# A change to a kernel

A Trainium2 kernel in raw Bass. Each change is traced through the code before it is run; then its result is given, and at the end why.

## The inputs

The reference program's inputs, by name, type and shape:

~~~text
L0_attn_x: float32 [2, 1024, 512]
L0_attn_log_decay: float32 [16]
L0_attn_Wq: float32 [512, 512]
L0_attn_Wk: float32 [512, 512]
L0_attn_Wv: float32 [512, 512]
L0_attn_Wo: float32 [512, 512]
L0_attn_Wg1: float32 [512, 32]
L0_attn_Wg2: float32 [32, 512]
L0_attn_norm_w: float32 [512]
L0_ffn_W1: float32 [2048, 512]
L0_ffn_W2: float32 [512, 2048]
L0_ffn_W3: float32 [2048, 512]
L1_attn_z: float32 [4, 512, 512]
L1_attn_W_bc: float32 [128, 512]
L1_attn_W_dt: float32 [512, 64]
L1_attn_b_dt: float32 [512]
L1_attn_A_log: float32 [512, 32]
L1_attn_D_param: float32 [512]
L1_ffn_w_gate_up: float32 [4096, 512]
L1_ffn_w_down: float32 [512, 2048]
~~~

## The kernel

This version passes the check below. Parts that the changes do not touch are left out, as marked.

~~~python
from contextlib import ExitStack
import concourse.bass as bass
from concourse import mybir
F32 = mybir.dt.float32
F32R = mybir.dt.float32r
BF16 = mybir.dt.bfloat16
I32 = mybir.dt.int32
ALU = mybir.AluOpType
ACT = mybir.ActivationFunctionType
P = 128
D = 512
KD = D // P
BATCH, SEQ = 2, 1024
TOK = BATCH * SEQ
TT = 512
# ... lines 16 to 18 left out
NH, HD = 16, 32
# ... lines 20 to 22 left out
NS = 32
# ... lines 24 to 36 left out
SLOTS = 3
# ... lines 38 to 40 left out
    def sb(self, name, shape, dt=F32):
        return self.ctx.enter_context(self.nc.sbuf_tensor(name, shape, dt))
    def ps(self, name, shape, dt=F32):
        return self.ctx.enter_context(self.nc.psum_tensor(name, shape, dt))
    def sem(self, name):
        return self.nc.alloc_semaphore(name)
# ... lines 47 to 52 left out
def attention_phase(nc, x, en, cn, w13b, w13x, x_dram, aw_d, ld_tok, ld_feat, ld_cols, wg1_d, wg2_d, nw_d, w2n, w2h):
    with ExitStack() as ctx:
        p = Prog(nc, ctx)
        const = p.sb("const", [P, CW])
        pre = p.sb("w_presplit_hi_lo", [P, SLOTS, 2, TT])
        early = pre[:, SLOTS - 1].rearrange("p a t -> p (a t)")
# ... lines 59 to 61 left out
        small = p.sb("attn_small", [P, NH + KD + KD + 1])
        ldt, ldf, nw = small[:, 0:NH], small[:, NH:NH + KD], small[:, NH + KD:NH + 2 * KD]
# ... lines 64 to 82 left out
        og, on = sig, sq
# ... lines 84 to 91 left out
        s_sm, s_early, s_const, s_aw = p.sem("attn_small_in"), p.sem("const_early_in"), p.sem("const_in"), [p.sem(f"attn_w{i}_in") for i in range(4)]
# ... lines 93 to 101 left out
        s_sc, s_pr = p.sem("scores_done"), p.sem("probs_ready")
# ... lines 103 to 105 left out
        s_bl, s_bs = ([p.sem(f"attn_presplit_{n}{b}") for b in range(SLOTS)] for n in ("in", "stored"))
        s_bh, s_bo = p.sem("attn_presplit_hi"), p.sem("attn_presplit_lo")
# ... lines 108 to 127 left out
        def by_dve(items):
            return sum(n in ("kT", "wo", "mb") for n in items)
        def taken(g):
            n = by_dve(ITEMS[:g + 1])
            return (s_dt, n) if by_dve(ITEMS[g:g + 1]) else (s_at, g + 1 - n)
# ... lines 133 to 155 left out
        with nc.Block() as block:
            @block.sync
            def _(sp):
# ... lines 159 to 186 left out
                def load_blocks(blocks):
                    for i in blocks:
                        if i >= SLOTS:
                            sp.wait_ge(s_bs[i % SLOTS], 16 * (i // SLOTS))
                        elif i == SLOTS - 1:
                            sp.wait_ge(s_dm, 1)
                        sp.dma_start(pre[:, i % SLOTS, 1], w13b[:, i // 2, i % 2]).then_inc(s_bl[i % SLOTS], 16)
                def store_blocks(blocks):
                    for i in blocks:
                        sp.wait_ge(s_bo, i + 1)
                        sp.dma_start(w13x[1, i // 2, :, :, i % 2], pre[:, i % SLOTS]).then_inc(s_bs[i % SLOTS], 16)
# ... lines 198 to 216 left out
                for b in range(SLOTS):
                    sp.wait_ge(s_bs[b], 16 * len(range(b, BLOCKS, SLOTS)))
            @block.tensor
            def _(pe):
                def body(rd):
# ... lines 222 to 251 left out
                    def sum_of_parts(name, parts):
                        out = bank(name)
                        pe.wait_ge(*rd.out(parts))
# ... lines 255 to 281 left out
                    def scores_of(c):
                        n = CPT * t + c
                        cs = slice(c * CH, (c + 1) * CH)
                        if not (rd.first and c == 0):
                            pe.wait_ge(s_pr, HPT * n)
# ... lines 287 to 312 left out
                    def from_chunk(c):
                        pe.wait_ge(s_pr, HPT * (CPT * t + c + 1))
# ... lines 315 to 379 left out
            def _(act):
                def weight_high(i):
                    act.wait_ge(s_aw[i], 16)
                    act.copy(aw_hi[:, i], raws[i % 2][:, :, :]).then_inc(s_wh, 1)
# ... lines 384 to 398 left out
                def body(rd):
# ... lines 400 to 404 left out
                    def blocks_high(blocks):
                        for i in blocks:
                            act.wait_ge(s_bl[i % SLOTS], 16 * (i // SLOTS + 1))
                            act.copy(pre[:, i % SLOTS, 0].bitcast(F32R), pre[:, i % SLOTS, 1]).then_inc(s_bh, 1)
# ... lines 409 to 435 left out
                    def high_of_normed():
                        act.wait_ge(s_pj, rd.base if rd.tail else rd.done("v", CPT - 1))
                        for k in range(KD):
                            act.wait_ge(s_on, KD * rd.prev + k + 2)
                            act.copy(onh[:, k], on[:, k]).then_inc(s_oh, 1)
# ... lines 441 to 448 left out
                    if not rd.first and not rd.tail:
                        act.wait_ge(s_pj, rd.base)
                        act.copy(xh[:, :, :], x[:, :, tok(t)]).then_inc(s_xh, 1)
                    if not rd.first:
                        blocks_high(beside_chunks(t))
                    if rd.first:
                        decays_of_features()
                        for k in range(KD):
                            act.wait_ge(s_x0[k], 16)
                            act.copy(xh[:, k], x[:, k, 0:TT]).then_inc(by_piece(k, s_xh, 1, p_xh)[0], 1)
                            act.wait_ge(s_w0[k], 16)
                            act.copy(aw_hi[:, 0, k], raws[0][:, k]).then_inc(by_piece(k, s_wh, 1, p_wh)[0], 1)
# ... lines 461 to 496 left out
                    act.copy(part[:, :], g1_ps).then_inc(s_g1, 1)
# ... lines 498 to 515 left out
            def _(pool):
                def blocks_low(blocks):
                    for i in blocks:
                        pool.wait_ge(s_bh, i + 1)
                        raw = pre[:, i % SLOTS, 1]
                        pool.tensor_tensor(raw.bitcast(F32R), raw, pre[:, i % SLOTS, 0], ALU.subtract).then_inc(s_bo, 1)
                def butterflies(j):
# ... lines 523 to 525 left out
                    for s in range(STAGES):
# ... lines 527 to 532 left out
                        pool.tensor_tensor(dst[:, :, 1], src[:, :, 0], src[:, :, 1], ALU.subtract).then_inc(s_bf, 1)
                for rd in ROUNDS[:NT]:
                    if not rd.first:
                        pool.wait_ge(s_xh, rd.t + 1)
                        for k in range(KD):
                            pool.tensor_tensor(xl[:, k], x[:, k, tok(rd.t)], xh[:, k].bitcast(F32),
                                               ALU.subtract).then_inc(s_xl, 1)
# ... lines 540 to 547 left out
            def _(dve):
# ... lines 549 to 554 left out
                for k in range(KD):
                    dve.wait_ge(*by_piece(k, s_xh, 1, p_xh))
                    dve.tensor_tensor(xl[:, k], x[:, k, 0:TT], xh[:, k].bitcast(F32), ALU.subtract)\
                       .then_inc(by_piece(k, s_xl, 1, p_xl)[0], 1)
                    dve.wait_ge(*by_piece(k, s_wh, 1, p_wh))
                    dve.tensor_tensor(aw_lo[:, 0, k], raws[0][:, k], aw_hi[:, 0, k].bitcast(F32), ALU.subtract)\
                       .then_inc(by_piece(k, s_wl, 1, p_wl)[0], 1)
                for i in range(1, 4):
                    dve.wait_ge(s_wh, i + 1)
                    dve.tensor_tensor(aw_lo[:, i], raws[i % 2][:, :, :], aw_hi[:, i].bitcast(F32), ALU.subtract).then_inc(s_wl, 1)
                dve.wait_ge(s_dexp, HPT * KD + KD + 2)
                dve.tensor_tensor(dmask[:, :, :, :].rearrange("p a b c -> p (a b) c"),
                                  dmask[:, :, :, :].rearrange("p a b c -> p (a b) c"),
                                  early[:, E_MASK:E_MASK + P].unsqueeze(1).to_broadcast([P, NH, CH]),
# ... lines 569 to 575 left out
                def body(rd):
# ... lines 577 to 583 left out
                    def centre_x():
                        dve.wait_ge(s_pj, rd.done("mb"))
                        for k in range(KD):
                            xt = x[:, k, tok(t - 2)]
                            dve.tensor_tensor(xt, xt, rd.bank("mb"), ALU.subtract)\
# ... lines 589 to 594 left out
                    def low_of_normed():
                        for k in range(KD):
                            dve.wait_ge(s_oh, KD * rd.prev + k + 1)
                            dve.tensor_tensor(onl[:, k], on[:, k], onh[:, k].bitcast(F32), ALU.subtract).then_inc(s_ol, 1)
# ... lines 599 to 611 left out
                    dve.tensor_tensor(qd[:, :, :].rearrange("p m (c i) -> p m c i", c=CPT),
                                      qT[:, :, :].rearrange("p m (c i) -> p m c i", c=CPT),
                                      qdec[:, :, :].unsqueeze(2).to_broadcast([P, KD, CPT, CH]),
# ... lines 615 to 617 left out
                    dve.tensor_tensor(st[:, :, :].rearrange("p m c -> p (m c)").bitcast(I32),
                                      st[:, :, :].rearrange("p m c -> p (m c)").bitcast(I32),
                                      live[:, t:t + 1].to_broadcast([P, KD * HD]),
# ... lines 621 to 637 left out
                    for c in range(CPT):
                        n = CPT * t + c
                        for j in range(HPT):
                            dve.wait_ge(s_sc, HPT * n + j + 1)
                            dve.tensor_tensor(pr[:, j], scores[:, j], dmask[:, j], ALU.mult).then_inc(s_pr, 1)
# ... lines 643 to 645 left out
                                                          in1=u_ps[:, m], op0=ALU.mult, op1=ALU.add)
                        mm.then_inc(s_st, 1)
                        dve.wait_ge(s_o, n + 1)
                        gated = sig[:, :, c * CH:(c + 1) * CH]
                        dve.scalar_tensor_tensor(out=gated, in0=gated, scalar=1.0, in1=o_ps[:, :, :],
                                                 op0=ALU.add, op1=ALU.mult).then_inc(s_og, 1)
                        dve.wait_ge(s_st, n + t + 2)
                for rd in ROUNDS:
                    body(rd)
QD = P // NS
QB = 32 // QD
JB = P // 32
SPO = JB * QB
# ... lines 659 to 664 stand in the diff
LAST_UNIT = 2 * NT * UNITS - 1
FIRST_TICK = -24
SCAN_TICK = 134
LAST_TICK = 2 * NT * PER_PASS + PIECES + 16
NORM_TILE = (2, 3, 0, 1, 0, 2, 3, 1, 0, 2, 1, 3, 2, 3)
NORM_TICK = (16, 28, 109, 205, 271, 301, 397, 460, 493, 526, 589, 658, 685, 781)
NORM_GAP = (0, 0, 0, 0, 0, 3, 0, 0, 3, 3, 3, 0, 3, 0)
NORM_SCRATCH = (1, 1, 0, 1, 1, 0, 1, 1, 0, 0, 1, 1, 0, 0)
PASSES_BEFORE_NORM = (0, 0, 1, 2, 2, 3, 4, 4, 5, 5, 6, 6, 7, 7)
NORM_WIDE = (2, 2, 2, 1, 1, 1, 1, 2, 1, 1, 1, 2, 2, 2)
NORM_BEFORE_FFN = (None, None, 0, 1, 4, 7, 9, 11)
NORM_AFTER_SCAN = NORM_BEFORE_FFN[NT:]
NORM_BEFORE_SCAN = (2, 3, 5, 6)
# ... lines 678 to 683 left out
PARTS_TICK = ((121, 139, 147, 155), (239, 247, 255, 263), (341, 349, 357, 365), (428, 436, 444, 452))
# ... lines 685 to 707 left out
PARTS_AT = at_tick_by_m(PARTS_TICK)
# ... lines 709 to 711 left out
PARTS_BEFORE_NORM = [sum(tick < b for row in PARTS_TICK for tick in row) for b in NORM_TICK]
EXP_TANH = "exp_and_others"
def down_at(tick):
    u, pos = divmod(tick, PIECES)
# ... lines 716 to 725 left out
def tile_of(o):
    return o // KD
def place(s):
    o, q = divmod(s, SPO)
    return o, q // JB, q % JB
def column(s):
    o, q = divmod(s, SPO)
    return (o % KD) * SPO + q
def carried(s):
    return tile_of(s // SPO) % TILES_PER_SEQ > 0
def keeps(s):
    return tile_of(s // SPO) % TILES_PER_SEQ < TILES_PER_SEQ - 1
def pairs_kept(s):
# ... lines 739 to 754 stand in the diff
        with ExitStack() as shared:
            q = Prog(nc, shared)
            soft_x = q.sb("soft_in_x_hi", [P, 2, KD, TT])
            delta_x = q.sb("delta_in_x_lo", [P, 2, KD, TT])
            sg = q.sb("silu_in_h_lo", [P, 4, TT])
        xh = p.sb("x_hi", [P, 2, KD, TT], F32R)
        xl = p.sb("x_lo", [P, 2, KD, TT], F32R)
        hl = p.sb("h_lo", [P, 4, TT], F32R)
        w13 = p.sb("w13", [P, W13, 2, 2, KD * P], F32R)
        w2 = p.sb("w2", [P, W2, 2, D], F32R)
# ... lines 765 to 772 stand in the diff
        wall = p.sb("w_rank_b_c", [P, KD, P])
        wdt = p.sb("w_dt", [RK, D])
        feat = p.sb("scan_feat", [P, 3 * KD])
        a = p.sb("a_neg", [P, KD * SPO])
# ... lines 777 to 787 stand in the diff
        eps = ones[:, P:P + 1]
        bdt, dskip, keep = feat[:, 0:KD], feat[:, KD:2 * KD], feat[:, 2 * KD:3 * KD]
        rbc = mean
        raw13 = [hc[:, 2 * b:2 * b + 2] for b in range(2)]
        raw2 = [hc[:, 4 + b] for b in range(2)]
        gate = p.ps("gate", [P, TT])
        up = p.ps("up", [P, TT])
        bank = p.ps("y_or_aux", [P, TT])
        da = p.ps("decay", [P, ND, TT])
        uu = p.ps("du_spread", [P, NU, TT])
        yb = p.ps("scan_y", [P, TT])
        s_const, s_a, s_cm, s_keep = (p.sem(n) for n in ("scan_const_in", "a_ready", "sum_weights_ready", "keep_ready"))
        s_g, s_u, s_th, s_sg, s_h, s_hh, s_hl, s_y, s_bank = (p.sem(n) for n in (
            "gate_done", "up_done", "tanh_done", "silu_done", "h_done", "h_hi", "h_lo", "y_done", "bank_taken"))
        s_raw13 = [p.sem(f"raw13_in{b}") for b in range(2)]
        s_raw2 = [p.sem(f"raw2_in{b}") for b in range(2)]
        s_hi13, s_lo13, s_hi2, s_lo2 = (p.sem(n) for n in ("w13_hi", "w13_lo", "w2_hi", "w2_lo"))
        s_st13 = [p.sem(f"w13_stored{b}") for b in range(W13)]
        s_st2 = [p.sem(f"w2_stored{b}") for b in range(W2)]
        s_in13 = [p.sem(f"w13_in{b}") for b in range(W13)]
        s_in2 = [p.sem(f"w2_in{b}") for b in range(W2)]
        s_bl, s_bh, s_bo, s_bs = (p.sem(f"presplit_{n}") for n in ("in", "hi", "lo", "stored"))
        s_m, s_c, s_q, s_v, s_r, s_x, s_xh, s_xl, s_out = (p.sem(f"norm_{n}") for n in (
            "mean", "centred", "squares", "var", "rstd", "x", "x_hi", "x_lo", "out"))
# ... lines 812 to 822 stand in the diff
            return divmod(unit // UNITS, NT)
        def squares_of(e):
            return soft_x[:, NORM_SCRATCH[e]]
        def soft_of(t):
            return soft_x[:, t % 2]
        def delta_of(t):
            return delta_x[:, t % 2]
        with nc.Block() as block:
            @block.sync
            def _(sp):
                def constants():
                    for place_, source in ((sel[:, :, :], sel_d), (ysel[:, :, :], ysel_d), (bsel[:, :], bsel_d),
                                           (wall[:, :, :], wall_d), (wdt[:, :], wdt_d), (feat[:, 0:2 * KD], fp_d),
# ... lines 836 to 848 left out
                def w2_store(idx):
                    sp.wait_ge(s_lo2, idx + 1)
                    sp.dma_start(w2x[0, idx], w2[:, idx % W2].bitcast(F32)).then_inc(s_st2[idx % W2], 16)
                def split_stored(sems, ring, idx):
                    layer, c = divmod(idx // NC // NT * NC + idx % NC, NC)
                    if not layer and idx < 2 * NC:
                        sp.wait_ge(sems[c % ring], 16 * (c // ring + 1))
                    if idx - ring < NC:
                        sp.wait_ge(sems[idx % ring], 16 * ((idx - ring) // ring + 1))
                    return layer, c
                def w13_load(idx):
                    sp.wait_ge(s_u, idx - W13 + 1)
                    layer, c = split_stored(s_st13, W13, idx)
                    sp.dma_start(w13[:, idx % W13].bitcast(F32), w13x[layer, c]).then_inc(s_in13[idx % W13], 16)
                def w2_load(idx):
                    sp.wait_ge(s_y, KD * (idx // HC - 1))
                    layer, c = split_stored(s_st2, W2, idx)
                    if layer:
                        sp.wait_ge(s_bs, 16 * NC)
                    sp.dma_start(w2[:, idx % W2].bitcast(F32), w2x[layer, c]).then_inc(s_in2[idx % W2], 16)
# ... lines 869 to 882 stand in the diff
                    sp.dma_start(parts_d[n], parts[:, :, :]).then_inc(s_wr, 16)
                    sp.wait_ge(s_ds, 16 * (n + 1))
# ... lines 885 to 894 stand in the diff
                    if s >= NR:
                        sp.wait_ge(s_da, s - NR + 2)
                    rows = delta_d[o, r * QD:(r + 1) * QD, j:j + 2].rearrange("d j t -> d (j t)")
                    sp.dma_start(dring[:, s % NR:s % NR + 2].rearrange("p j t -> p (j t)"),
                                 rows.unsqueeze(0).to_broadcast([NS, QD, 2 * TT])).then_inc(s_dr[pair % (NR // 2)], 16)
                def tile_out(e):
                    t = NORM_TILE[e]
                    for k in range(KD):
                        sp.wait_ge(s_x, KD * e + k + 1)
                        sp.dma_start(out[:, k, tok(t)], x[:, k, tok(t)]).then_inc(s_out, 16)
                raw13_load(0)
                raw13_load(1)
                raw2_load(0)
                raw2_load(1)
                constants()
                for tick in range(FIRST_TICK, LAST_TICK):
                    unit, pos = divmod(tick, PIECES)
                    if (tick + 20) % 6 == 0 and 2 <= (tick + 20) // 6 < NC:
                        raw13_load((tick + 20) // 6)
                    if (tick + 8) % 6 == 0 and 0 <= (tick + 8) // 6 < NC:
                        w13_store((tick + 8) // 6)
                    if (tick - 4) % 6 == 0 and 0 <= (tick - 4) // 6 < NC:
                        w2_store((tick - 4) // 6)
                    if (tick + 7) % 6 == 0 and 2 <= (tick + 7) // 6 < NC:
                        raw2_load((tick + 7) // 6)
                    if (tick + 11) % 6 == 0 and NC <= (tick + 11) // 6 < CHUNKS:
                        w13_load((tick + 11) // 6)
                    if pos < HC and NC <= HC * unit + pos < CHUNKS:
                        w2_load(HC * unit + pos)
                    if tick - 6 in PRE_AT:
                        pre_store(PRE_AT[tick - 6])
                    if tick in PRE_AT:
# ... lines 927 to 932 stand in the diff
                            stack_load(PARTS_AT[tick - 8][1])
                    s = tick - SCAN_TICK
# ... lines 935 to 940 stand in the diff
                    if step == 18 and 2 <= o + 1 < NO:
                        stack_load(o + 1)
                    for e in NORM_AT_END:
                        if tick == SCALE_TICK_END[e]:
                            tile_out(e)
                sp.wait_ge(s_out, 16 * NT * KD)
            @block.tensor
            def _(pe):
                def gate_up(unit, i, half):
                    c, branch, k = i // 4, i // 2 % 2, i % 2 * 2 + half
                    idx = HC * unit + c
                    f = unit // UNITS
# ... lines 953 to 985 left out
                def ffn(tick, half):
                    unit, pos = divmod(tick, PIECES)
                    if down_at(tick):
                        down(*down_at(tick), half)
                    elif pos % 3 != 2 and 0 <= unit <= LAST_UNIT:
                        gate_up(unit, pos - pos // 3, half)
                def mean_parts(e):
# ... lines 993 to 996 left out
                    if e in NORM_AFTER_SCAN:
                        pe.wait_ge(s_yo, KD * (t + 1))
# ... lines 999 to 1024 left out
                def states_of(t, i):
                    pe.wait_ge(s_bank, TURN["states", (t, i)])
                    r = slice(RK + i * NS, RK + (i + 1) * NS)
# ... lines 1028 to 1031 left out
                def bank_turn(tick, half):
                    if tick in MEAN_PARTS_AT and half == 0:
                        mean_parts(MEAN_PARTS_AT[tick])
                    if tick in MEAN_AT and half == (NORM_GAP[MEAN_AT[tick]] == 0):
                        mean_of(MEAN_AT[tick])
                    if tick in VAR_PARTS_AT and half == 0:
                        var_parts(VAR_PARTS_AT[tick])
                    if tick in VAR_AT and half == (NORM_GAP[VAR_AT[tick]] == 0):
                        var_of(VAR_AT[tick])
                    if tick in RANK_AT:
                        rank_of(RANK_AT[tick], half)
                    if tick in STATES_AT and half == 0:
                        states_of(*STATES_AT[tick])
                    if tick in DT_AT and half == 0:
# ... lines 1046 to 1066 stand in the diff
                    o, r, _ = place(s)
                    pe.wait_ge(s_hc, s + JB)
                    if r == 0 and o >= 1:
                        pe.wait_ge(s_yo, o)
                    for j in range(JB):
                        mm = pe.matmul(yb[j * 32:(j + 1) * 32, :], ysel[:, r, :], hc[:, (s + j) % NC_],
                                       start=(r == 0), stop=(r == QB - 1), skip_group_check=True,
                                       tile_position=(0, j * 32))
# ... lines 1075 to 1087 stand in the diff
                    if s >= LAG and (s - LAG) % JB == JB - 1 and s - LAG < STEPS:
                        sum_states((s - LAG) // JB)
                    ffn(tick, 1)
            @block.scalar
            def _(act):
                def a_neg():
                    act.wait_ge(s_const, 112)
                    act.activation(a[:, :], a[:, :], ACT.Exp).then_inc(s_a, 1)
                    act.wait_ge(s_a, 1)
                    act.mul(a[:, :], a[:, :], -1.0).then_inc(s_a, 1)
                def w13_high(idx):
                    act.wait_ge(s_raw13[idx % 2], 16 * (idx // 2 + 1))
                    if idx >= W13:
                        act.wait_ge(s_u, idx - W13 + 1)
                        act.wait_ge(s_st13[idx % W13], 16 * (idx // W13))
                    act.copy(w13[:, idx % W13, 0], raw13[idx % 2]).then_inc(s_hi13, 1)
                def w2_high(idx):
                    act.wait_ge(s_raw2[idx % 2], 16 * (idx // 2 + 1))
                    if idx >= W2:
                        act.wait_ge(s_y, KD * (idx // HC - 1))
                        act.wait_ge(s_st2[idx % W2], 16 * (idx // W2))
                    act.copy(w2[:, idx % W2, 0], raw2[idx % 2]).then_inc(s_hi2, 1)
                def pre_high(i):
# ... lines 1111 to 1117 stand in the diff
                        act.wait_ge(s_y, KD * (idx // HC - 1))
                    act.activation(sg[:, idx % 4], gate[:, :], ACT.Tanh, scale=0.5).then_inc(s_th, 1)
                def h_high(idx):
                    act.wait_ge(s_h, idx + 1)
                    act.copy(hh[:, idx % 4], sg[:, idx % 4]).then_inc(s_hh, 1)
                def mean_parts(e):
                    act.wait_ge(s_mp, e + 1)
                    if e:
                        act.wait_ge(s_x, KD * e)
                    act.mul(mean[:, :], bank[:, :], HD / D).then_inc(s_bank, 1)
                def mean_copy(e):
                    act.wait_ge(s_m, e + 1)
                    act.copy(mean[:, :], bank[:, :]).then_inc(s_bank, 1)
                def var_parts(e):
                    act.wait_ge(s_vp, e + 1)
                    act.mul(rstd[:, :], bank[:, :], HD / D).then_inc(s_bank, 1)
                def inverse_root(e):
                    act.preload_act_table_set(LOG_EXP)
                    act.wait_ge(s_v, e + 1)
                    act.activation(rstd[:, :], bank[:, :], ACT.Ln, bias=eps).then_inc(s_bank, 1)
                    act.wait_ge(s_bank, TURN["var", e] + 1)
                    act.activation(rstd[:, :], rstd[:, :], ACT.Exp, scale=-0.5).then_inc(s_r, 1)
                    act.preload_act_table_set(EXP_TANH)
                def square(e, k):
                    act.wait_ge(s_c, KD * e + k + 1)
                    if k == 0 and e:
# ... lines 1144 to 1149 stand in the diff
                        act.wait_ge(s_x, KD * NORM_BEFORE_FFN[f] + k + 1)
                    if f >= 2 and k == 0:
                        act.wait_ge(s_u, NC * (f - 1))
# ... lines 1153 to 1158 stand in the diff
                    act.copy(rbc[:, :], bank[:, :]).then_inc(s_bank, 1)
                def states_copy(t, i):
                    act.wait_ge(s_bc, 2 * t + i + 1)
                    if t >= 2:
                        act.wait_ge(s_hc, KD * SPO * (t - 1))
                    act.copy((brep, crep)[i][:, t % 2], bank[:, :]).then_inc(s_bank, 1)
                def dt_take(t, m):
                    act.wait_ge(s_dt, KD * t + m + 1)
                    if m == 0:
                        act.wait_ge(s_u, NC * (t + 1))
                    act.activation(soft_of(t)[:, m], bank[:, :], ACT.Abs, bias=bdt[:, m:m + 1]).then_inc(s_ab, 1)
                    act.activation(delta_of(t)[:, m], bank[:, :], ACT.Relu, bias=bdt[:, m:m + 1]).then_inc(s_bank, 1)
                def soft(t, ms):
                    n, part = KD * t + ms[-1] + 1, soft_of(t)[:, ms[0]:ms[-1] + 1]
                    act.wait_ge(s_ab, n)
                    act.activation(part, part, ACT.Exp, scale=-1.0).then_inc(s_ex, len(ms))
                    act.preload_act_table_set(LOG_EXP)
                    act.wait_ge(s_ex, n)
                    act.activation(part, part, ACT.Ln, bias=1.0).then_inc(s_so, len(ms))
                    act.preload_act_table_set(EXP_TANH)
                def part_high(t, m):
                    n = KD * t + m
# ... lines 1181 to 1190 stand in the diff
                        act.wait_ge(s_dr[pair % (NR // 2)], 16 * (pair // (NR // 2) + 1))
                    if s >= ND:
# ... lines 1193 to 1215 stand in the diff
                        mean_parts(MEAN_PARTS_AT[tick])
                    if tick in MEAN_AT:
                        mean_copy(MEAN_AT[tick])
                    if tick in VAR_PARTS_AT:
                        var_parts(VAR_PARTS_AT[tick])
                    if tick in VAR_AT:
                        inverse_root(VAR_AT[tick])
                    if tick in RANK_AT:
                        rank_copy(RANK_AT[tick])
                    if tick in STATES_AT:
                        states_copy(*STATES_AT[tick])
                    if tick in DT_AT:
                        dt_take(*DT_AT[tick])
# ... lines 1229 to 1232 left out
                    if s >= 4 and s % 2 == 0 and s - 4 < STEPS and keeps(s - 4):
                        carry(s - 4)
# ... lines 1235 to 1253 left out
                    if tick - 2 in PARTS_AT:
                        part_high(*PARTS_AT[tick - 2])
                    if tick - 5 in PARTS_AT:
                        part_mid(*PARTS_AT[tick - 5])
# ... lines 1258 to 1260 left out
            def _(dve):
                def x_low_of_first():
                    for k in range(KD):
                        dve.wait_ge(s_xh, k + 1)
                        dve.tensor_tensor(xl[:, 0, k], x[:, k, tok(0)], xh[:, 0, k].bitcast(F32),
                                          ALU.subtract).then_inc(s_xl, 1)
                def w13_low_of_first():
                    dve.wait_ge(s_hi13, 1)
                    dve.tensor_tensor(w13[:, 0, 1], raw13[0], w13[:, 0, 0].bitcast(F32),
                                      ALU.subtract).then_inc(s_lo13, 1)
# ... lines 1271 to 1283 left out
                def centre(e, k):
                    xt = x[:, k, tok(NORM_TILE[e])]
                    if k == 0:
                        dve.wait_ge(s_bank, TURN["mean", e] + 1)
                    dve.tensor_tensor(xt, xt, mean[:, :], ALU.subtract).then_inc(s_c, 1)
                def scale(e, k):
                    xt = x[:, k, tok(NORM_TILE[e])]
                    if k == 0:
                        dve.wait_ge(s_r, e + 1)
                    dve.tensor_tensor(xt, xt, rstd[:, :], ALU.mult).then_inc(s_x, 1)
                def step_size(t, m):
                    dve.wait_ge(s_so, KD * t + m + 1)
                    dve.wait_ge(s_bank, TURN["dt", (t, m)] + 1)
                    dve.tensor_tensor(delta_of(t)[:, m], delta_of(t)[:, m], soft_of(t)[:, m], ALU.add).then_inc(s_de, 1)
                def step_input(t, m):
# ... lines 1299 to 1311 stand in the diff
                    if s % JB == BY_POOL:
                        dve.wait_ge(s_dp, s // JB + 1)
                        data = dp[:, (s // JB) % 2]
                    else:
                        dve.wait_ge(s_db, by_dve(s) + 1)
                        data = db[:, by_dve(s) % NB]
                    if s >= NH:
                        dve.wait_ge(s_hc, s - NH + 1)
                        if keeps(s - NH):
                            dve.wait_ge(s_ca, pairs_kept(s - NH))
                    if carried(s):
                        dve.wait_ge(s_ca, pairs_kept(s - KD * SPO))
                        initial = last[:, column(s):column(s) + 1]
                    else:
                        initial = 0.0
                    dve.tensor_tensor_scan(hs[:, s % NH], da[:, s % ND], data, initial,
                                           ALU.mult, ALU.add).then_inc(s_hs, 1)
                def leave(o):
                    m = o % KD
                    xt = x[:, m, tok(tile_of(o))]
                    if o == 0:
                        dve.wait_ge(s_keep, 1)
                    dve.wait_ge(s_ys, QB * (o + 1))
                    dve.scalar_tensor_tensor(out=xt, in0=xt, scalar=keep[:, m:m + 1], in1=yb[:, :],
                                             op0=ALU.mult, op1=ALU.add).then_inc(s_yo, 1)
# ... lines 1337 to 1340 left out
                for tick in range(FIRST_TICK, LAST_TICK):
                    s = tick - SCAN_TICK
                    if 0 <= s < STEPS:
                        scan(s)
                    if 0 <= s + 1 < STEPS and (s + 1) % JB != BY_POOL:
# ... lines 1346 to 1352 left out
                    if s >= SPO and s % SPO == 7 and s // SPO <= NO:
                        leave(s // SPO - 1)
# ... lines 1355 to 1358 left out
                    if tick in PARTS_AT:
                        step_size(*PARTS_AT[tick])
                    if tick - 1 in PARTS_AT:
                        step_input(*PARTS_AT[tick - 1])
                    if tick == 30:
                        dve.wait_ge(s_const, 112)
                        dve.tensor_scalar(keep, dskip, 1.0, None, ALU.add).then_inc(s_keep, 1)
            @block.gpsimd
            def _(pool):
                def w13_low(idx):
                    pool.wait_ge(s_hi13, idx + 1)
                    if idx == 1:
                        pool.wait_ge(s_lo13, 1)
                    pool.tensor_tensor(w13[:, idx % W13, 1], raw13[idx % 2], w13[:, idx % W13, 0].bitcast(F32),
                                       ALU.subtract).then_inc(s_lo13, 1)
                def w2_low(idx):
                    pool.wait_ge(s_hi2, idx + 1)
                    pool.tensor_tensor(w2[:, idx % W2, 1], raw2[idx % 2], w2[:, idx % W2, 0].bitcast(F32),
# ... lines 1377 to 1383 stand in the diff
                                       ALU.subtract).then_inc(s_hl, 1)
                def x_low(f, k):
                    pool.wait_ge(s_xh, KD * f + k + 1)
                    if f == 1 and k == 0:
                        pool.wait_ge(s_xl, KD)
# ... lines 1389 to 1407 stand in the diff
                        pool.wait_ge(s_bank, TURN["states", (s // (KD * SPO), 1)] + 1)
                    pool.wait_ge(s_hs, s + 1)
                    if s >= NC_:
                        pool.wait_ge(s_ys, (s - NC_) // JB + 1)
                    pool.tensor_tensor(hc[:, s % NC_], hs[:, s % NH], crep[:, tile_of(s // SPO) % 2],
                                       ALU.mult).then_inc(s_hc, 1)
                for tick in range(FIRST_TICK, LAST_TICK):
                    s = tick - SCAN_TICK
                    if s == -1:
                        inject(0)
                        inject(1)
                    if 0 <= s - 1 < STEPS:
                        times_c(s - 1)
                    if s >= JB and s % JB == 0 and s // JB + 1 < STEPS // JB:
                        inject(s // JB + 1)
# ... lines 1423 to 1434 left out
                    if tick - 3 in PARTS_AT:
                        part_rest(*PARTS_AT[tick - 3])
                    if tick - 6 in PARTS_AT:
                        part_low(*PARTS_AT[tick - 6])
                    if tick - 4 in PRE_AT:
                        pre_low(PRE_AT[tick - 4])
def program(nc, x_d, en, cn, w2n, aw, ld_tok, ld_feat, ld_cols, wg1_d, wg2_d, nw_d, w13a, sel_d, ysel_d, bsel_d,
            wall_d, wdt_d, fp_d, al_d, w13b, w2b, out):
    w13x = nc.dram_tensor("w13_split", (2, NC, P, 2, 2, KD * P), F32, kind="Internal").ap()
    w2h = nc.dram_tensor("w2_hadamard", (P, HID // P, D), F32, kind="Internal").ap()
    with ExitStack() as ctx:
# ... lines 1446 to 1448 left out
        trunk_phase(nc, x, w13a, w2h, w13x, w2b, sel_d, ysel_d, bsel_d, wall_d, wdt_d, fp_d, al_d, out)
def kernel(**inputs):
# ... lines 1451 to 1456 left out
    def chunked(w1t, w3t):
        both = np.stack([rows(w1t), rows(w3t)], axis=1).reshape(P, 2, KD, NC, P)
# ... lines 1459 to 1475 left out
    pn, pd = i // QD, i % QD
    sel = np.zeros((3, 32, QB, P), ml_dtypes.bfloat16)
    ysel = np.zeros((P, QB, 32), f)
    for r in range(QB):
        sel[:, r * QD + pd, r, i] = 1
        ysel[i, r, r * QD + pd] = 1
    dd = (np.arange(KD)[:, None, None] * P + np.arange(JB)[None, None, :] * 32
          + np.arange(QB)[None, :, None] * QD).reshape(-1)
# ... lines 1484 to 1487 left out
    bsel[RK + NS + pn, i] = 1
    arrays = {
# ... lines 1490 to 1494 left out
        "attn_w": np.stack([rows(n[f"L0_attn_{w}"]) for w in ("Wq", "Wk", "Wv", "Wo")]),
        "ld_tok": np.ascontiguousarray(np.broadcast_to(ld, (P, NH))),
# ... lines 1497 to 1502 left out
        "selectors": sel.reshape(3 * 32, QB, P),
# ... lines 1504 to 1510 left out
        "w2b": rows(n["L1_ffn_w_down"].T),
    }
    nc = bacc.Bacc("TRN2", target_bir_lowering=False, num_devices=1)
    args = [nc.dram_tensor(f"in_{k}", a.shape, mybir.dt.from_np(a.dtype), kind="ExternalInput").ap()
            for k, a in arrays.items()]
    out = nc.dram_tensor("out_t", (P, KD, TOK), F32, kind="ExternalOutput").ap()
# ... lines 1517 to 1520 left out
~~~

## The check

Each version is built for the chip and then run in the instruction-level simulator with its race detector on. The run must end, and the outputs must be finite and agree with the reference within bounds. A version can fail by a data race, a semaphore race, a deadlock, NaN or inf, wrong values, a read of memory that it has not written, or a refusal by the build. The simulator fills memory that was never written with NaN and refuses most reads of bytes that still belong to an earlier tile.

## Change 1, to the kernel above

~~~diff
--- before.py
+++ after.py
@@ -659,6 +659,7 @@
 NO = NT * KD
 STEPS = NO * SPO
 BY_POOL = JB - 1
+PD = 32 * BY_POOL
 PIECES = 3 * KD
 PER_PASS = UNITS * PIECES
 CHUNKS = 2 * NT * NC
@@ -739,16 +740,12 @@
     return sum(keeps(2 * i) for i in range(s // 2 + 1))
 def by_dve(s):
     return s - s // JB
-def spread_turn(s):
-    quad, j = divmod(s, JB)
-    if j == BY_POOL:
-        return JB * quad - 3 if quad else 0
-    return JB * quad + 2 + j - (quad == STEPS // JB - 1)
 def trunk_phase(nc, x, w13a, w2a, w13x, w2b, sel_d, ysel_d, bsel_d, wall_d, wdt_d, fp_d, al_d, out):
     w2x = nc.dram_tensor("w2_split", (2, NC, P, 2, D), F32, kind="Internal").ap()
-    parts_d = nc.dram_tensor("delta_x_parts", (NO, P, 3, TT), BF16, kind="Internal").ap()
+    parts_d = nc.dram_tensor("delta_x_parts", (NO, PD, 3, TT), BF16, kind="Internal").ap()
+    du_d = nc.dram_tensor("delta_x", (NO, QD, QB, TT), F32, kind="Internal").ap()
     delta_d = nc.dram_tensor("delta", (NO, QB * QD, JB, TT), F32, kind="Internal").ap()
-    ND, NU, NB, NH, NC_, NR, LAG = 2, 2, 2, 6, 7, 6, 5
+    ND, NU, NB, NH, NC_, NR, NP, LAG = 2, 2, 2, 6, 7, 6, 3, 5
     W13, W2 = 3, 4
     with ExitStack() as ctx:
         p = Prog(nc, ctx)
@@ -765,8 +762,8 @@
         hh = p.sb("h_hi", [P, 4, TT], F32R)
         mean = p.sb("mean_or_rank", [P, TT])
         rstd = p.sb("rstd", [P, TT])
-        parts = p.sb("delta_x_parts_out", [P, 3, TT], BF16)
-        pre = p.sb("w_presplit", [P, 3, TT])
+        parts = p.sb("delta_x_parts_out", [PD, 3, TT], BF16)
+        pre = p.sb("w2_presplit", [P, 2, TT])
         sel = p.sb("selectors", [3 * 32, QB, P], BF16)
         ysel = p.sb("sum_selectors", [P, QB, 32])
         bsel = p.sb("state_selectors", [P, P])
@@ -777,11 +774,11 @@
         ones = p.sb("sum_weights_eps", [P, P + 1])
         brep = p.sb("b_rep", [P, 2, TT])
         crep = p.sb("c_rep", [P, 2, TT])
-        stk = p.sb("stack", [3 * 32, 2, JB, TT], BF16)
+        stk = p.sb("stack", [3 * 32, 2, BY_POOL, TT], BF16)
         dring = p.sb("delta_on_states", [P, NR, TT])
         db = p.sb("d_b", [P, NB, TT])
         dp = p.sb("d_b_by_pool", [P, 2, TT])
-        us = p.sb("du_copied", [P, TT])
+        pring = p.sb("delta_x_on_states", [P, NP, TT])
         hs = p.sb("h_states", [P, NH, TT])
         hc = p.sb("h_times_c", [P, NC_, TT])
         last = p.sb("h_last", [P, KD * SPO])
@@ -812,11 +809,12 @@
         s_mp, s_vp = p.sem("norm_mean_parts"), p.sem("norm_var_parts")
         s_rm, s_bc, s_dt, s_ab, s_ex, s_so, s_de, s_du, s_p0, s_p1, s_p2, s_p3 = (p.sem(f"prep_{n}") for n in (
             "rank_mm", "states_mm", "dt_mm", "abs", "exp", "soft", "delta", "du", "high", "rest", "mid", "low"))
-        s_wr, s_ds = p.sem("parts_stored"), p.sem("delta_stored")
+        s_wr, s_ds, s_dx = p.sem("parts_stored"), p.sem("delta_stored"), p.sem("delta_x_stored")
+        s_pr = [p.sem(f"delta_x_on_states{b}_in") for b in range(NP)]
         s_dr = [p.sem(f"delta_on_states{b}_in") for b in range(NR // 2)]
         s_ld = [p.sem(f"stack_in{b}") for b in range(2)]
-        s_uu, s_da, s_db, s_hs, s_hc, s_ys, s_yo, s_ca, s_us, s_dp = (p.sem(f"scan_{n}") for n in (
-            "du_spread", "decay", "db", "h", "hc", "ysum", "yout", "carry", "du_copied", "db_by_pool"))
+        s_uu, s_da, s_db, s_hs, s_hc, s_ys, s_yo, s_ca, s_dp = (p.sem(f"scan_{n}") for n in (
+            "du_spread", "decay", "db", "h", "hc", "ysum", "yout", "carry", "db_by_pool"))
         def loads(idx, ring):
             return (idx - NC) // ring + 1
         def layer_tile(unit):
@@ -869,14 +867,26 @@
                 def pre_load(c):
                     if c:
                         sp.wait_ge(s_bo, c)
-                    sp.dma_start(pre[:, 0], w2b[:, c]).then_inc(s_bl, 16)
+                    sp.dma_start(pre[:, 1], w2b[:, c]).then_inc(s_bl, 16)
                 def pre_store(c):
                     sp.wait_ge(s_bo, c + 1)
-                    sp.dma_start(w2x[1, c], pre[:, 1:3]).then_inc(s_bs, 16)
+                    sp.dma_start(w2x[1, c], pre[:, :]).then_inc(s_bs, 16)
                 def delta_store(t, m):
                     n = KD * t + m
                     sp.wait_ge(s_de, n + 1)
                     sp.dma_start(delta_d[n].rearrange("d j t -> j d t"), delta_of(t)[:, m]).then_inc(s_ds, 16)
+                def delta_x_store(t, m):
+                    n = KD * t + m
+                    sp.wait_ge(s_du, n + 1)
+                    sp.dma_start(du_d[n].rearrange("d r t -> r d t"), soft_of(t)[PD:P, m]).then_inc(s_dx, 16)
+                def delta_x_load(quad):
+                    o, r = divmod(quad, QB)
+                    if r == 0 or quad < NP:
+                        sp.wait_ge(s_dx, 16 * (o + 1))
+                    if quad >= NP:
+                        sp.wait_ge(s_dp, quad - NP + 1)
+                    sp.dma_start(pring[:, quad % NP], du_d[o, :, r].unsqueeze(0).to_broadcast([NS, QD, TT]))\
+                      .then_inc(s_pr[quad % NP], 16)
                 def parts_store(t, m):
                     n = KD * t + m
                     sp.wait_ge(s_p3, n + 1)
@@ -885,10 +895,10 @@
                 def stack_load(o):
                     sp.wait_ge(s_wr, 16 * (o + 1))
                     if o >= 2:
-                        sp.wait_ge(s_uu, SPO * (o - 1) + 1)
+                        sp.wait_ge(s_uu, BY_POOL * QB * (o - 1))
                     for i in range(3):
                         sp.dma_start(stk[i * 32:(i + 1) * 32, o % 2],
-                                     parts_d[o, :, i].rearrange("(j d) t -> d j t", j=JB)).then_inc(s_ld[o % 2], 16)
+                                     parts_d[o, :, i].rearrange("(j d) t -> d j t", j=BY_POOL)).then_inc(s_ld[o % 2], 16)
                 def delta_load(pair):
                     s = 2 * pair
                     o, r, j = place(s)
@@ -927,6 +937,7 @@
                         pre_load(PRE_AT[tick])
                     if tick - 2 in PARTS_AT:
                         delta_store(*PARTS_AT[tick - 2])
+                        delta_x_store(*PARTS_AT[tick - 2])
                     if tick - 8 in PARTS_AT:
                         parts_store(*PARTS_AT[tick - 8])
                         if PARTS_AT[tick - 8] in ((0, 0), (0, 1)):
@@ -935,6 +946,12 @@
                     if s == -4:
                         for pair in range(NR // 2):
                             delta_load(pair)
+                        for quad in range(NP):
+                            delta_x_load(quad)
+                    if s >= 0 and s % JB == 2 and s // JB + NP + 1 < STEPS // JB:
+                        if s == 2:
+                            delta_x_load(NP)
+                        delta_x_load(s // JB + NP + 1)
                     if s >= 0 and s % 2 == 1 and s + NR - 1 < STEPS:
                         delta_load((s + NR - 1) // 2)
                     o, step = divmod(tick - SCAN_TICK, SPO)
@@ -1046,21 +1063,11 @@
                         dt_of(*DT_AT[tick])
                 def spread_input(s):
                     o, r, j = place(s)
-                    i = spread_turn(s)
-                    if s % SPO in (BY_POOL, 0):
+                    i = by_dve(s)
+                    if s % SPO == 0:
                         pe.wait_ge(s_ld[o % 2], 48 * (o // 2 + 1))
-                    if i == 2:
-                        pe.wait_ge(s_us, 1)
-                    elif i == 3:
-                        pe.wait_ge(s_us, 2)
-                    elif i > 3:
-                        quad, turn = divmod(i - NU - 2, JB)
-                        if turn == BY_POOL and quad + 3 > STEPS // JB:
-                            pe.wait_ge(s_db, by_dve(JB * quad + JB) + 1)
-                        elif turn == BY_POOL:
-                            pe.wait_ge(s_us, quad + 3)
-                        else:
-                            pe.wait_ge(s_db, by_dve(JB * quad + turn) + 1)
+                    if i >= NU:
+                        pe.wait_ge(s_db, i - NU + 1)
                     pe.matmul(uu[:, i % NU], sel[:, r, :], stk[:, o % 2, j]).then_inc(s_uu, 1)
                 def sum_states(quad):
                     s = JB * quad
@@ -1075,13 +1082,8 @@
                     mm.then_inc(s_ys, 1)
                 for tick in range(FIRST_TICK, LAST_TICK):
                     s = tick - SCAN_TICK
-                    if s == -1:
-                        spread_input(BY_POOL)
-                        spread_input(JB + BY_POOL)
                     if 0 <= s + 1 < STEPS and (s + 1) % JB != BY_POOL:
                         spread_input(s + 1)
-                    if 0 <= s and s % JB == 2 and s + 2 * JB + 1 < STEPS:
-                        spread_input(s + 2 * JB + 1)
                     bank_turn(tick, 0)
                     ffn(tick, 0)
                     bank_turn(tick, 1)
@@ -1111,7 +1113,7 @@
                     act.wait_ge(s_bl, 16 * i + 16)
                     if i:
                         act.wait_ge(s_bs, 16 * i)
-                    act.copy(pre[:, 1].bitcast(F32R), pre[:, 0]).then_inc(s_bh, 1)
+                    act.copy(pre[:, 0].bitcast(F32R), pre[:, 1]).then_inc(s_bh, 1)
                 def tanh(idx):
                     act.wait_ge(s_g, idx + 1)
                     if idx >= 4:
@@ -1144,6 +1146,7 @@
                         act.wait_ge(s_v, e)
                         act.wait_ge(s_u, NC * PASSES_BEFORE_NORM[e])
                         act.wait_ge(s_p3, PARTS_BEFORE_NORM[e])
+                        act.wait_ge(s_dx, 16 * PARTS_BEFORE_NORM[e])
                     act.activation(squares_of(e)[:, k], x[:, k, tok(NORM_TILE[e])], ACT.Square).then_inc(s_q, 1)
                 def x_high(f, k):
                     if f >= 2:
@@ -1153,6 +1156,7 @@
                         if f < 2 + NT:
                             act.wait_ge(s_p3, KD * (f - 1))
                             act.wait_ge(s_ds, 16 * KD * (f - 1))
+                            act.wait_ge(s_dx, 16 * KD * (f - 1))
                     act.copy(xh[:, f % 2, k], x[:, k, tok(f % NT)]).then_inc(s_xh, 1)
                 def rank_copy(t):
                     act.wait_ge(s_rm, t + 1)
@@ -1181,10 +1185,10 @@
                     act.wait_ge(s_du, n + 1)
                     if n:
                         act.wait_ge(s_wr, 16 * n)
-                    act.copy(parts[:, 0], soft_of(t)[:, m]).then_inc(s_p0, 1)
+                    act.copy(parts[:, 0], soft_of(t)[0:PD, m]).then_inc(s_p0, 1)
                 def part_mid(t, m):
                     act.wait_ge(s_p1, KD * t + m + 1)
-                    act.copy(parts[:, 1], soft_of(t)[:, m]).then_inc(s_p2, 1)
+                    act.copy(parts[:, 1], soft_of(t)[0:PD, m]).then_inc(s_p2, 1)
                 def decay(s):
                     pair = s // 2
                     if s % 2 == 0:
@@ -1193,23 +1197,12 @@
                         act.wait_ge(s_hs, s - ND + 1)
                     act.activation(da[:, s % ND], dring[:, s % NR], ACT.Exp,
                                    scale=a[:, column(s):column(s) + 1]).then_inc(s_da, 1)
-                def copy_input(quad):
-                    i = spread_turn(JB * quad + BY_POOL)
-                    act.wait_ge(s_uu, i + 1)
-                    if quad:
-                        act.wait_ge(s_dp, quad)
-                    act.copy(us[:, :], uu[:, i % NU]).then_inc(s_us, 1)
                 def carry(s):
                     act.wait_ge(s_hs, s + 2)
                     act.copy(last[:, column(s):column(s) + 2], hs[:, s % NH:s % NH + 2, TT - 1]).then_inc(s_ca, 1)
                 act.preload_act_table_set(EXP_TANH)
                 for tick in range(FIRST_TICK, LAST_TICK):
                     s = tick - SCAN_TICK
-                    if s == -1:
-                        copy_input(0)
-                        copy_input(1)
-                    if 0 <= s < STEPS and s % JB == BY_POOL and s // JB + 2 < STEPS // JB:
-                        copy_input(s // JB + 2)
                     if 0 <= s + 1 < STEPS:
                         decay(s + 1)
                     if tick in MEAN_PARTS_AT:
@@ -1299,13 +1292,13 @@
                     dve.wait_ge(s_de, KD * t + m + 1)
                     dve.tensor_tensor(soft_of(t)[:, m], delta_of(t)[:, m], x[:, m, tok(t)], ALU.mult).then_inc(s_du, 1)
                 def inject(s):
-                    i = spread_turn(s)
+                    i = by_dve(s)
                     if s % (KD * SPO) == 0:
                         dve.wait_ge(s_bank, TURN["states", (s // (KD * SPO), 0)] + 1)
                     dve.wait_ge(s_uu, i + 1)
-                    if by_dve(s) >= NB:
+                    if i >= NB:
                         dve.wait_ge(s_hs, s - 1 if s % JB else s - 2)
-                    dve.tensor_tensor(db[:, by_dve(s) % NB], uu[:, i % NU], brep[:, tile_of(s // SPO) % 2],
+                    dve.tensor_tensor(db[:, i % NB], uu[:, i % NU], brep[:, tile_of(s // SPO) % 2],
                                       ALU.mult).then_inc(s_db, 1)
                 def scan(s):
                     dve.wait_ge(s_da, s + 1)
@@ -1377,7 +1370,7 @@
                                        ALU.subtract).then_inc(s_lo2, 1)
                 def pre_low(i):
                     pool.wait_ge(s_bh, i + 1)
-                    pool.tensor_tensor(pre[:, 2].bitcast(F32R), pre[:, 0], pre[:, 1], ALU.subtract).then_inc(s_bo, 1)
+                    pool.tensor_tensor(pre[:, 1].bitcast(F32R), pre[:, 1], pre[:, 0], ALU.subtract).then_inc(s_bo, 1)
                 def h_low(idx):
                     pool.wait_ge(s_hh, idx + 1)
                     pool.tensor_tensor(hl[:, idx % 4], sg[:, idx % 4], hh[:, idx % 4].bitcast(F32),
@@ -1389,19 +1382,19 @@
                     pool.tensor_tensor(xl[:, f % 2, k], x[:, k, tok(f % NT)],
                                        xh[:, f % 2, k].bitcast(F32), ALU.subtract).then_inc(s_xl, 1)
                 def part_rest(t, m):
-                    rest = soft_of(t)[:, m]
+                    rest = soft_of(t)[0:PD, m]
                     pool.wait_ge(s_p0, KD * t + m + 1)
                     pool.tensor_tensor(rest, rest, parts[:, 0], ALU.subtract).then_inc(s_p1, 1)
                 def part_low(t, m):
                     pool.wait_ge(s_p2, KD * t + m + 1)
-                    pool.tensor_tensor(parts[:, 2], soft_of(t)[:, m], parts[:, 1], ALU.subtract).then_inc(s_p3, 1)
+                    pool.tensor_tensor(parts[:, 2], soft_of(t)[0:PD, m], parts[:, 1], ALU.subtract).then_inc(s_p3, 1)
                 def inject(quad):
-                    pool.wait_ge(s_us, quad + 1)
+                    pool.wait_ge(s_pr[quad % NP], 16 * (quad // NP + 1))
                     if JB * quad % (KD * SPO) == 0:
                         pool.wait_ge(s_bank, TURN["states", (JB * quad // (KD * SPO), 0)] + 1)
                     if quad >= 2:
                         pool.wait_ge(s_hs, JB * (quad - 1))
-                    pool.tensor_tensor(dp[:, quad % 2], us[:, :], brep[:, tile_of(JB * quad // SPO) % 2],
+                    pool.tensor_tensor(dp[:, quad % 2], pring[:, quad % NP], brep[:, tile_of(JB * quad // SPO) % 2],
                                        ALU.mult).then_inc(s_dp, 1)
                 def times_c(s):
                     if s % (KD * SPO) == 0:
~~~

### Trace

1. The hunks in order:
 - Adds `PD = 32 * 3 = 96`.
 - Drops `spread_turn`; `parts_d` shrinks to 96 rows; adds DRAM `du_d (NO, 4, 8, 512)` and `NP = 3`.
 - SBUF: `parts` on 96 partitions, `pre` from 3 slots to 2, `stk` from 4 columns to 3, `us` out, `pring` in.
 - Semaphores: `s_dx`, `s_pr[3]` in; `s_us` out.
 - SP: `pre_load` into `pre[:, 1]`, `pre_store` of all of `pre`, new `delta_x_store` and `delta_x_load`, new `stack_load` count, new calls.
 - PE: `spread_input` turn and waits, three calls removed.
 - ACT: `pre_high` slots swapped, `s_dx` waits in `square` and `x_high`, parts on 0:96, `copy_input` removed.
 - DVE: `inject` index.
 - Pool: `pre_low` in place, parts on 0:96, `inject` reads `pring`.

2. Numbers: QD = 4, QB = 8, JB = 4, SPO = 32. The four rows of `PARTS_TICK` give NT = 4, so NO = 16 and STEPS = 512. Space per partition: `pre` −2048, `us` −2048, `stk` −2048, `pring` +6144, net 0. `parts` keeps its per-partition bytes. Space closes.

3. Layout of the new route. `delta_x_store` writes `soft_of(t)[96:128, m]` to `du_d[n]` viewed as `r d t`, so partition 96 + 4r + d lands at `[d, r]`. `delta_x_load` broadcasts `du_d[o, :, r]` over NS = 32, so partition 4n + d holds channel d. The selector has `sel[:, r * QD + pd, r, i] = 1` with `pd` the within-group index and `pn = i // QD`; both routes place the same channel on the same partition. The values agree, and the DMA endpoints are SBUF and DRAM only.

4. Does `part_rest` alter bytes that `delta_x_store` reads? Pool writes `soft_of(t)[0:PD, m]`, partitions 0 to 95; the store reads 96 to 127. These are disjoint. Reuse as `xh[f % 2]` waits `s_dx, 16 * KD * (f - 1)`: f = 2 needs 64, the four stores of tile 0. `square` has the matching count. These overwrites are covered.

5. PE and DVE spread. For s = 0, 1, 2, 4, 5, `by_dve` gives i = 0, 1, 2, 3, 4. Bank i % 2 is taken again after `s_db` reaches i − 1, the read of turn i − 2. A middle case: s = 32 gives i = 24, wait 23. DVE's `inject(4)` waits `s_hs` 2, and the previous user of `db[1]` was scan 1. `inject(5)` waits 4, and the previous user of `db[0]` was scan 2. The last DVE turn, s = 510, is i = 383 and waits for 382. The removed `s_us` waits had only the removed copies to protect. This closes.

6. `stack_load(o)` waits `24 * (o - 1)` on `s_uu`. For o = 2 that is 24, all spreads of o = 0. For o = 15 it is 336, all of o = 0 to 13. Slot `o % 2` is free.

7. `pring` and progress. At s = −4 quads 0, 1, 2 load. At s = 2 quads 3 and 4 load, needing `s_dp` 1 and 2; pool's `inject(0)` and `inject(1)` stand at s = −1. At s = 6 quad 5 needs 3, and `inject(2)` stands at s = 4. At s = 494 quad 127 needs 125, and `inject(124)` stands at s = 492. Slot reuse follows the consuming multiply, and each `s_pr` has one load in flight. No cycle appears.

8. Does one semaphore `s_dx` carry two stores at once? Stores of n = 0, 1, 2, 3 stand at ticks 123, 141, 149, 157. The wait at tick 130 is for 16, with only store 0 issued. Quad 8 loads at s = 18, tick 152, and waits `s_dx` 32. By then stores 1 and 2 are both issued, and between them SP waits on `s_ds` in `parts_store(1)` but on no `s_dx`. The Trainium skill's DMA page warns that two DMAs in flight on one semaphore can fill each other's count. Part of store 2 can therefore help meet 32 while store 1 is still partial. ACT's waits near there do not separate them: the norm ticks are 109 and 205, and `x_high(2)` waits for 64. This is a possible semaphore race, first at tick 152.

9. The pre-split ring. The chain for block c is: load to `pre[:, 1]`, `pre_high` to `pre[:, 0]`, `pre_low` in place on `pre[:, 1]`, then `sp.dma_start(w2x[1, c], pre[:, :])` adding to `s_bs`. The next load runs `sp.wait_ge(s_bo, c)` and `sp.dma_start(pre[:, 1], w2b[:, c])`. For c = 1 it waits `s_bo >= 1`, the pool's subtraction of block 0. The store of block 0 waits for the very same value and then reads both slots.

10. Before the change the load wrote slot 0 while the store read slots 1 and 2, so `s_bo` was enough. Now load 1 writes the bytes store 0 reads. Is there another order? The only per-block wait on the store is in `pre_high`: `act.wait_ge(s_bs, 16 * i)`. It comes after `s_bl` reaches `16 * i + 16`, which means after the overwriting load has landed, too late to guard slot 1. `w2_load` waits for all of `s_bs` only for layer 1. In the printed SP waits before the load nothing covers `s_bs`.

11. Could the shared SP queue order them? The loop issues `pre_store` at `tick - 6` before a same-tick `pre_load`, so issue order can be right. The Trainium skill's DMA page says that placing both on the same queue is no substitute for waiting on the completion semaphore, and that nothing orders DMAs across the 16 engines. Its statement that an earlier descriptor has finished reading once a later one completes is per engine queue, and gives no wait before the later write starts. The attention phase's in-place ring, by contrast, runs `sp.wait_ge(s_bs[i % SLOTS], ...)` before reloading a slot. The exposure repeats for every c from 1 to NC − 1.

12. The values of `PRE_AT` are left out, so its tick against 152 cannot be formed. Spacing alone adds no semaphore edge, so the overlap of accesses remains unordered at any spacing.

13. Weighing: layout, counts, banks and space hold. Two faults remain. The reload of `pre[:, 1]` against the still unacknowledged `pre_store` lacks an ordering edge on every schedule and recurs for each block. The shared `s_dx` count depends on two stores overlapping. The first ranks higher, so the forecast is a data race on `w2_presplit`, with a semaphore race on `s_dx` as the alternative.

Verdict before the run: it fails with a data race (chance of passing: 8 in 100).

### Result

The version failed with a semaphore race.

~~~text
SemaphoreRace: SP (I-3916) waits for semaphore $229 delta_x_stored >= 32, which can be met by SP (I-3873) (incremented it to 32) and also by SP (I-3907) (incremented it to 48): on hardware the wait may pass after either.
~~~

## Trying a fix

Step 8 found it: SP's wait for `delta_x_stored >= 32`, quad 8's load, counts store 1 (I-3873), while store 2 (I-3907, to 48) is unordered. Each `delta_x_store` must await its predecessors' completion. The reload hazard of steps 9 to 11 needs `pre_load` to await `s_bs`.

~~~diff
--- before.py
+++ after.py
@@ -867,5 +867,5 @@
                 def pre_load(c):
                     if c:
-                        sp.wait_ge(s_bo, c)
+                        sp.wait_ge(s_bs, 16 * c)
                     sp.dma_start(pre[:, 1], w2b[:, c]).then_inc(s_bl, 16)
                 def pre_store(c):
@@ -879,4 +879,6 @@
                     n = KD * t + m
                     sp.wait_ge(s_du, n + 1)
+                    if n:
+                        sp.wait_ge(s_dx, 16 * n)
                     sp.dma_start(du_d[n].rearrange("d r t -> r d t"), soft_of(t)[PD:P, m]).then_inc(s_dx, 16)
                 def delta_x_load(quad):
~~~

Store n now starts only after `s_dx` holds 16 * n, so every uncounted increment follows the counted ones, for SP and ACT alike. No semaphore or SBUF is added. The wait needs only earlier DMAs. `pre_load(c)` waits for stores 0 to c - 1; it would deadlock if the left-out `PRE_AT` spacing were under 6 ticks, but then the reload would spoil the block anyway. A further hidden race remains possible. Chance of passing: 85 in 100.

The patched version passed the check.

The run confirms that both hunks together pass, and that `PRE_AT` spacing causes no deadlock; a chip run was not made. The `s_dx` hunk cures the semaphore race and gives up overlap between successive stores. "must await" is too strong: a store issued after the wait that does not count it would be safe for that wait too. "needs `pre_load` to await `s_bs`" is unproven: no message named that reload, and no run tested that hunk alone.

## Why change 1 failed

The deciding rule is that, among DMA stores on one semaphore, an increment which a wait does not count is safe only when it is ordered after the wait or after the increments counted. Before the change, the stored parts were kept one at a time by `act.wait_ge(s_wr, 16 * n)` in `part_high`; `s_dx` had no such wait.

A wrong result on a chip is possible (not run). The two access patterns likely have slowest dims 8 and 32, so k = 8 by the skill's rule, and SP posts the other 8 at once. With 16 from store 0, 16 + 8 + 8 = 32 could arrive with none of store 1's data landed, and unwritten `du_d` could be read. How likely that is depends on timing.

The trace in hindsight. Step 8 found the reported fault, with its stores and its tick. Step 13 then ranked it second because it "depends on two stores overlapping". The check asks whether the increments are ordered, and no printed wait orders them. The neighbour shows the contrast: `parts_store` ends with `sp.wait_ge(s_ds, 16 * (n + 1))`, at ticks 147 and 155, before `delta_store` 2 and 3 at 149 and 157.

Step 13 put first the reload of `pre[:, 1]` behind `pre_store`, from steps 9 to 11, as lacking an edge "on every schedule". Here an earlier read is followed by a later write. Within one queue of one DMA engine that order holds; across engines, over which the packets may be spread, it does not. Step 11's "gives no wait before the later write starts" is false within one such queue, and step 12's "unordered at any spacing" holds only for packets on different engines. The failing run named no race there, and the patched version adds a wait, so its pass does not show whether one was needed. Whether the unguarded reload is safe on a chip stays open.

To carry over. When a change adds repeated DMA stores on one semaphore and a consumer waits for an intermediate multiple of 16, check that every increment the wait does not count is ordered after the increments it counts, or after the wait itself. A found case with neither order should not rank below a reuse hazard between two DMAs on one queue.
